# A change to a kernel

A Trainium2 kernel in raw Bass. Each change is traced through the code before it is run; then its result is given, and at the end why.

## The inputs

From the reference program:

~~~python
kernel_name = 'mk_seq_preln_d2_jaxref_r8_08bd29'
~~~

The reference program's inputs, by name, type and shape:

~~~text
L0_attn_x: float32 [4, 512, 128]
L0_attn_w_qkv: float32 [128, 384]
L0_attn_scale: float32 [16, 1, 1]
L0_attn_w_out: float32 [128, 128]
L0_attn_b_out: float32 [128]
L0_ffn_router_w: float32 [128, 16]
L0_ffn_router_b: float32 [16]
L0_ffn_w1: float32 [16, 128, 256]
L0_ffn_b1: float32 [16, 256]
L0_ffn_w2: float32 [16, 256, 128]
L0_ffn_b2: float32 [16, 128]
L1_attn_W_attn: float32 [3072, 128]
L1_attn_b_attn: float32 [3072]
L1_attn_W_proj: float32 [128, 1024]
L1_attn_b_proj: float32 [128]
L1_ffn_w_router: float32 [128, 8]
L1_ffn_w1: float32 [8, 128, 512]
L1_ffn_b1: float32 [8, 512]
L1_ffn_w2: float32 [8, 512, 128]
L1_ffn_b2: float32 [8, 128]
~~~

## The kernel

This version passes the check below. Parts that the changes do not touch are left out, as marked.

~~~python
import math
from contextlib import ExitStack
import numpy as np
import concourse.bass as bass
from concourse import mybir
F32 = mybir.dt.float32
F32R = mybir.dt.float32r
I32 = mybir.dt.int32
BF16 = mybir.dt.bfloat16
U32 = mybir.dt.uint32
ALU = mybir.AluOpType
ACT = mybir.ActivationFunctionType
AX = mybir.AxisListType
P = 128
# ... lines 15 to 25 left out
    for sem in sems:
        eng.sem_inc(sem, LEAD)
class Steps:
    def __init__(self, it, per, before=0, per_trip=None):
# ... lines 30 to 32 left out
    def count(self, ins):
        self.n += 1
    def done(self, n=None):
# ... lines 36 to 38 left out
def build(nc, a, out):
    B, N, C = a["x"].shape
    NT = N // P
    T = B * NT
    H = 16
    D1 = a["wv1"].shape[1] // H
# ... lines 45 to 47 left out
    E0, _, I0 = a["w1_0"].shape
    E1 = a["w_all1"].shape[0]
    I1 = (a["w_all1"].shape[2] - 1) * P // (2 * P + 1)
    with ExitStack() as ctx:
        def sb(name, shape, dt=F32):
            return ctx.enter_context(nc.sbuf_tensor(name, shape, dt))
        def sem(name):
            return ctx.enter_context(nc.semaphore(name))
# ... lines 56 to 73 left out
        b1t0 = sb("b1t0", [P, E0 * I0 // P])
        psum = ctx.enter_context(nc.psum_tensor("psum", [P, 8, 512], F32))
        banks = [psum[:, i, :] for i in range(8)]
        attn_weights = [
            None,
            [None, None, None, sb("wo1", [P, H * D1 // P, C])],
        ]
        wq1_hi = sb("wq1_hi", [P, H // 2, P], F32R)
        wk1_hi = sb("wk1_hi", [P, H // 2, P], F32R)
        wv1_hi = sb("wv1_hi", [P, H * D1], F32R)
        w_loaded = [sem("w_loaded0"), sem("w_loaded1")]
        wq1_lo = sb("wq1_lo", [P, H // 2, P], F32R)
# ... lines 86 to 91 stand in the diff
                sp.dma_start(dst[:], a[f"{name}{layer}"]).then_inc(w_loaded[layer], 16)
        x_loaded = sem("x_loaded")
        const_loaded = sem("const_loaded")
        scales_loaded = sem("scales_loaded")
        scales_ready = sem("scales_ready")
        consts = sem("consts")
        passed = sem("passed")
        vacant = sem("vacant")
        SLOTS_L1 = ((T * P - E1) // 256 + E1) * 256
        sorted_x = nc.dram_tensor("sorted_x", [SLOTS_L1, 2 * C + 2], F32)
        shares = nc.dram_tensor("shares", [T * P // 512, E0, 512], F32)
# ... lines 103 to 110 left out
        with nc.Block() as block:
            @block.sync
            def _(sp):
# ... lines 114 to 141 left out
        class Routing:
            def __init__(self, at):
                def sbt(name, shape, dt=F32):
                    return at.enter_context(nc.sbuf_tensor(f"r0_{name}", shape, dt))
                def s_(name):
                    return at.enter_context(nc.semaphore(f"r0_{name}"))
# ... lines 148 to 164 left out
                self.comb = sbt("comb", [P, B, E0, NT])
                self.comb_t = sbt("comb_t", [E0 * NT, B, P])
                self.share = sbt("share", [P, 2, B, N])
                self.w1s = sbt("w1s", [P, 2, I0])
                self.w2s = sbt("w2s", [P, 2, I0 // P, C])
                self.w1_hi = sbt("w1_hi", [P, 2, I0], F32R)
# ... lines 171 to 179 stand in the diff
                self.shifted = s_("shifted")
                self.router_exp = s_("router_exp")
                self.comb_ready = s_("comb_ready")
                self.comb_stored = s_("comb_stored")
                self.share_in = [s_("share_even"), s_("share_odd")]
                self.weights = [s_("weights_even"), s_("weights_odd")]
                self.w_split = s_("w_split")
                self.steps = 0
            def count(self, ins):
                self.steps += 1
            def tiles(self, q):
                return range(q * NT, (q + 1) * NT), slice(q * NT, (q + 1) * NT)
            def dve_stats(self, dve, q):
                tiles, ts = self.tiles(q)
                for t in tiles:
                    self.count(dve.bn_stats(self.st[:, t, :], x_tok[:, t, :]).then_inc(self.step, 1))
            def dve_aggr(self, dve, q):
                tiles, ts = self.tiles(q)
                dve.wait_ge(self.step, self.steps)
                for t in tiles:
# ... lines 200 to 209 stand in the diff
                pool.wait_ge(self.var_ready, q + 1)
                n = q * 9
                if q == 0:
                    pool.memset(self.power[:], -0.5).then_inc(self.root_step, 1)
                    pool.wait_ge(self.root_step, 1)
                n += 1
                pool.tensor_tensor(y, v, self.power[:], ALU.pow).then_inc(self.root_step, 1)
                for k in range(2):
                    pool.wait_ge(self.root_step, n + 4 * k + 1)
                    pool.tensor_tensor(z, y, y, ALU.mult).then_inc(self.root_step, 1)
                    pool.wait_ge(self.root_step, n + 4 * k + 2)
                    pool.tensor_tensor(z, z, v, ALU.mult).then_inc(self.root_step, 1)
                    pool.wait_ge(self.root_step, n + 4 * k + 3)
                    pool.tensor_scalar(z, z, -0.5, 1.5, ALU.mult, ALU.add).then_inc(self.root_step, 1)
                    pool.wait_ge(self.root_step, n + 4 * k + 4)
                    pool.tensor_tensor(y, y, z, ALU.mult).then_inc(self.root_step, 1)
            def pool_norm(self, pool, q):
                tiles, ts = self.tiles(q)
                pool.wait_ge(self.root_step, (q + 1) * 9 + 1)
                for i, t in enumerate(tiles):
                    ins = pool.tensor_scalar(self.xn[:, i, :], x_tok[:, t, :], self.mv[:, t, 0:1], self.rs[:, t:t + 1],
                                             ALU.subtract, ALU.mult)
# ... lines 232 to 240 stand in the diff
                ins.then_inc(self.xn_ready, 1)
            def dve_high(self, dve, q):
                cols = slice(q * N, (q + 1) * N)
                dve.tensor_copy(self.xt_hi[:, cols], self.xt[:]).then_inc(self.xt_split, 1)
            def dve_low(self, dve, q):
                cols = slice(q * N, (q + 1) * N)
                dve.wait_ge(self.xt_split, 2 * q + 1)
                dve.tensor_tensor(self.xt_lo[:, cols], self.xt[:], self.xt_hi[:, cols].bitcast(F32),
                                  ALU.subtract).then_inc(self.xt_split, 1)
            def dve_logits(self, dve, q, bank):
                _, ts = self.tiles(q)
                return dve.tensor_tensor(self.lg[:, ts, :], bank[:, 0:NT * E0].rearrange("p (t e) -> p t e", e=E0),
                                         rb0[:].unsqueeze(1).to_broadcast([P, NT, E0]), ALU.add)
            def dve_shift(self, dve, q):
                _, ts = self.tiles(q)
                self.count(dve.memset(self.pr[:, ts, E0:], 2.0).then_inc(self.step, 1))
                self.count(dve.tensor_reduce(self.mx[:, ts], self.lg[:, ts, :], AX.X, ALU.max).then_inc(self.step, 1))
                dve.wait_ge(self.step, self.steps)
                dve.tensor_tensor(self.lg[:, ts, :], self.lg[:, ts, :], self.mx[:, ts].unsqueeze(2).to_broadcast([P, NT, E0]),
                                  ALU.subtract).then_inc(self.shifted, 1)
            def act_exp(self, act, q):
                _, ts = self.tiles(q)
                act.wait_ge(self.shifted, q + 1)
                act.activation(self.pr[:, ts, 0:E0], self.lg[:, ts, :], ACT.Exp).then_inc(self.router_exp, 1)
            def dve_largest(self, dve, q):
                tiles, ts = self.tiles(q)
# ... lines 267 to 305 left out
        def attention0(R):
            UNITS = 4
            PER = H // UNITS
            NU = B * UNITS
            ITEMS = PER * NT
            NS = NU * ITEMS
# ... lines 312 to 315 left out
            SPLITS = 12
            D0 = C // H
            def fills_at(s):
# ... lines 319 to 323 left out
                if p == 1 and u == 3 and b + 1 < B:
# ... lines 325 to 327 left out
                if p == 5 and u == 1 and b < B:
# ... lines 329 to 331 left out
                if p == 11 and U + 1 < NU:
# ... lines 333 to 343 stand in the diff
                return out
            NSTEP = NS + 3 * ITEMS
# ... lines 346 to 356 left out
            with ExitStack() as at:
                def sbt(name, shape, dt=F32):
                    return at.enter_context(nc.sbuf_tensor(f"{name}_0", shape, dt))
                def s_(name):
# ... lines 361 to 367 stand in the diff
                sd = sbt("sd", [P, T])
                rs = sbt("rs", [P, T])
                xn = sbt("xn", [P, NT, C])
                xb = sbt("xb", [P, N])
# ... lines 372 to 376 left out
                high = sbt("high", [P, 2, N], F32R)
# ... lines 378 to 389 left out
                s_bank = banks[0:4]
                e_bank = banks[4:6]
                o_bank = banks[6]
# ... lines 393 to 472 left out
                def pe_mask(pe, a):
                    U, j = divmod(a, ITEMS)
                    i, g = divmod(j, PER)
                    K = P * (i + 1)
# ... lines 477 to 482 left out
                def pe_score(pe, a):
                    U, j = divmod(a, ITEMS)
                    i, g = divmod(j, PER)
                    K = P * (i + 1)
                    rows = slice(32 * g, 32 * g + 32)
                    pe.matmul(s_bank[a % 4][:, 0:K], q1[rows, U % 2, i * P:K], kst[rows, U % 3, 0:K], start=False, stop=True,
                              skip_group_check=True).then_inc(scored, 1)
                def pe_shift(pe, c):
                    U, j = divmod(c, ITEMS)
                    kb, g = divmod(j, PER)
                    W = N - P * kb
                    rows = slice(32 * g, 32 * g + 32)
# ... lines 495 to 500 left out
                def pe_pv(pe, r):
# ... lines 502 to 508 left out
                    for g in range(PER):
                        mm_ = pe.matmul(o_bank[32 * g:32 * g + VW, kb * P:N], v_aug[:, b % 2, kb, PER * u + g, :],
# ... lines 511 to 516 stand in the diff
                    for use in FIRST:
                        pe_fill(pe, use)
                    for s0 in range(0, NSTEP, 2):
                        both = (s0, s0 + 1)
                        for s in both:
                            if s < NS:
                                pe_mask(pe, s)
                        for s in both:
                            if s < NS:
                                pe_score(pe, s)
                            if LAG <= s < NS + LAG:
                                pe_shift(pe, s - LAG)
                        for s in both:
                            if s >= PV_LAG and (s - PV_LAG) % NT == 0 and s - PV_LAG < NS:
# ... lines 531 to 536 stand in the diff
                        c.count(dve.bn_stats(st[:, i, :], x_tok[:, i, :]).then_inc(dve_step, 1))
                    dve.wait_ge(dve_step, c.done())
                    for i in tiles:
                        c.count(dve.bn_aggr(mv[:, i, :], st[:, i, :]).then_inc(dve_step, 1))
                    dve.wait_ge(dve_step, c.done())
                    dve.tensor_scalar(ve[:, t], mv[:, t, 1], EPS, None, ALU.add).then_inc(var_ready, 1)
                def dve_invert_root(dve, c, part, t, done=None):
                    dve.wait_ge(root_ready, part + 1)
                    c.count(dve.reciprocal(rs[:, t], sd[:, t]).then_inc(dve_step, 1))
# ... lines 546 to 594 left out
                def dve_route(dve, s):
                    b, l = divmod(s, UNITS * ITEMS)
                    if 1 <= b < B:
                        if l == 48:
                            R.dve_stats(dve, b - 1)
# ... lines 600 to 620 stand in the diff
                    i, g = divmod(j, PER)
                    K = P * (i + 1)
# ... lines 623 to 625 left out
                    dve.tensor_reduce(top[:, U % 2, i, g:g + 2], psum[:, a % 4:a % 4 + 2, 0:K], AX.X, ALU.max).then_inc(reduced, 1)
                def dve_program(dve):
# ... lines 628 to 641 left out
                    for s in range(NSTEP + 1):
                        for use in fills_at(s - 1) if s else []:
                            if use[0] in BY_DVE:
                                dve_drain(dve, use)
# ... lines 646 to 651 stand in the diff
                def act_drain(act, use):
                    kind, n = use
# ... lines 654 to 657 left out
                    elif kind == "q":
                        if n:
                            act.wait_ge(f_dve, dve_no["q", n - 1])
                        ins = act.activation(high[:, 0, :], bank[:], ACT.Identity, bias=zero[:],
# ... lines 662 to 684 left out
                def act_exp(act, c):
                    j = c % ITEMS
                    W = N - P * (j // PER)
                    act.wait_ge(shifted, c + 2)
                    if c >= PR:
                        act.wait_ge(pv_done, (c - PR) // PER + 1)
                    act.activation(pT[:, c % PR:c % PR + 2, 0:W], psum[:, 4:6, 0:W], ACT.Exp).then_inc(exped, 1)
# ... lines 692 to 696 left out
                def act_program(act):
# ... lines 698 to 703 left out
                    for s in range(NSTEP + 1):
# ... lines 705 to 707 left out
                        if LAG <= s < NS + LAG and s % 2 == 0:
                            act_exp(act, s - LAG)
                        if s >= PV_LAG and (s - PV_LAG) % ITEMS == ITEMS - PER:
                            U = (s - PV_LAG) // ITEMS
                            if U < NU:
                                act_out(act, U)
# ... lines 714 to 719 stand in the diff
                    pool.tensor_scalar(bq[:], scale_in[:], rowmask[:, 1:2], None, ALU.mult).then_inc(scales_ready, 1)
                    pool.tensor_scalar(bqs[:], bqk_in[:, 0, :], -1.0 / math.sqrt(D1), None,
                                       ALU.mult).then_inc(scales_ready, 1)
# ... lines 723 to 746 left out
                def pool_norm(pool, b):
# ... lines 748 to 750 left out
                    for i in range(NT):
                        t = b * NT + i
                        ins = pool.tensor_scalar(xn[:, i, :], x_tok[:, t, :], mv[:, t, 0:1], rs[:, t:t + 1],
                                                 ALU.subtract, ALU.mult)
                    ins.then_inc(xn_ready, 1)
                def pool_rows(pool, U):
                    rows = mm[:, U % 2, :, :].rearrange("p i (g w) -> p i g w", w=32)
                    pool.wait_ge(reduced, ITEMS // 2 * (U + 1))
                    if U >= 2:
                        pool.wait_ge(filled, fill_no["m", U - 2] + 1)
                    pool.tensor_copy(rows[:, :, :, 24].bitcast(F32R), top[:, U % 2]).then_inc(m_high, 1)
                    pool.wait_ge(m_high, U + 1)
                    pool.tensor_tensor(rows[:, :, :, 25], top[:, U % 2], rows[:, :, :, 24],
# ... lines 764 to 779 stand in the diff
                def pool_program(pool):
                    pool_scales(pool)
# ... lines 782 to 784 left out
                    for r in range(NU * NT):
                        if r == 0:
                            pool_rows(pool, 0)
# ... lines 788 to 803 stand in the diff
                    for u in range(2):
                        pool.wait_ge(R.weights[u], 32)
                        R.split_one(pool, u, u, 0)
                        R.split_one(pool, u, u, 1)
                with nc.Block() as block:
                    @block.sync
                    def _(sp):
# ... lines 811 to 821 stand in the diff
                    @block.tensor
                    def _(pe):
                        pe_program(pe)
                    @block.vector
                    def _(dve):
                        dve_program(dve)
                    @block.scalar
                    def _(act):
                        act_program(act)
                    @block.gpsimd
                    def _(pool):
                        pool_program(pool)
        def attention1():
# ... lines 835 to 837 left out
            NS = B * SLOTS1
            KEEP = max(1, int(N * 0.2)) - 1
            PAD = -KEEP % 8
# ... lines 841 to 844 left out
            WOFF = [OFF[i] + PAD * i for i in range(NT)]
# ... lines 846 to 900 left out
            with ExitStack() as at:
                def sbt(name, shape, dt=F32):
                    return at.enter_context(nc.sbuf_tensor(f"{name}_1", shape, dt))
                def s_(name):
                    return at.enter_context(nc.semaphore(f"{name}_1"))
# ... lines 906 to 970 left out
                def pe_fill(pe, use):
# ... lines 972 to 996 left out
                    elif kind == "rs":
                        K = P * (j + 1)
# ... lines 999 to 1023 left out
                def pe_score(pe, n):
                    b, i, p = place(n)
                    K = P * (i + 1)
# ... lines 1027 to 1029 left out
                    for h in range(2):
                        rows = slice(64 * h, 64 * h + 64)
                        pe.matmul(s_bank[h][:, 0:K], q_sb[rows, b % 2, p, i * P:K], k_sb[rows, b % 2, p, 0:K],
                                  start=True, stop=True).then_inc(scored, 1)
                def pe_turn(pe, n):
                    _, i, _ = place(n)
# ... lines 1036 to 1043 left out
                def pe_pv(pe, n):
# ... lines 1045 to 1050 left out
                    bank = o_bank[n // 4 % 2]
                    cols = slice(p % 4 * P, p % 4 * P + P)
                    for kb in range(i + 1):
                        for h in range(2):
                            c = (2 * p + h) * D1
                            mm = pe.matmul(bank[64 * h:64 * h + 64, cols], v_sb[:, b % 2, kb, c:c + D1],
                                           pt[:, (2 * n + h) % 4, kb * P:(kb + 1) * P],
# ... lines 1058 to 1064 stand in the diff
                    for n in range(NSTEP):
                        if n < NS:
                            pe_score(pe, n)
                        if TURN_LAG <= n < NS + TURN_LAG:
                            pe_turn(pe, n - TURN_LAG)
                        if PV_LAG <= n < NS + PV_LAG:
# ... lines 1071 to 1098 left out
                def dve_drain(dve, use):
# ... lines 1100 to 1104 left out
                    elif kind == "rs":
                        K = P * (j + 1)
                        ins = dve.scalar_tensor_tensor(out=rl[:, OFF[j]:OFF[j] + K], in0=bank[:, 0:K], scalar=0.0,
                                                       in1=rneg[:, N - K:N], op0=ALU.min, op1=ALU.mult)
                    elif kind == "dec":
                        K = P * (j + 1)
# ... lines 1111 to 1144 left out
                def dve_bias(dve, n, h):
                    b, i, p = place(n)
                    K = P * (i + 1)
# ... lines 1148 to 1159 left out
                def dve_program(dve):
                    for i in range(NT):
                        K = WOFF[i] + P * (i + 1)
# ... lines 1163 to 1197 left out
                def act_root(act, part, t):
                    act.wait_ge(var_ready, part + 1)
                    act.activation(sd[:, t], ve[:, t], ACT.Sqrt).then_inc(root_ready, 1)
# ... lines 1201 to 1216 left out
                def act_exp(act, n, h):
                    _, i, _ = place(n)
                    K = P * (i + 1)
                    k = (2 * n + h) % PR
                    act.wait_ge(biased, 2 * n + h + 1)
                    act.activation(probs[:, k, 0:K], probs[:, k, 0:K], ACT.Exp, bias=rowmin[:, k:k + 1], scale=-1.0,
                                   accum_out=rsum[:, k:k + 1]).then_inc(exped, 1)
                def act_copy(act, n, h):
                    _, i, _ = place(n)
                    K = P * (i + 1)
# ... lines 1227 to 1259 left out
                def pool_penalty(pool, t):
                    b, i = divmod(t, NT)
                    K = P * (i + 1)
# ... lines 1263 to 1274 left out
                def pool_norm(pool, n):
                    _, i, _ = place(n)
                    K = P * (i + 1)
# ... lines 1278 to 1304 left out
                with nc.Block() as block:
                    @block.tensor
                    def _(pe):
                        pe_program(pe)
                    @block.vector
                    def _(dve):
                        dve_program(dve)
                    @block.scalar
                    def _(act):
                        act_program(act)
                    @block.gpsimd
                    def _(pool):
                        pool_program(pool)
        def experts0(R):
            E, I, TOPK = E0, I0, 4
            NF = I // P
            HB = 4
            LOOK = 3
            CH = T * P // 512
            TC = T // CH
            UNITS = E * CH
            LAST = CH - 1
            w1d, w2d = a["w1_0"], a["w2_0"]
            with ExitStack() as at:
                def sbt(name, shape, dt=F32):
                    return at.enter_context(nc.sbuf_tensor(f"m0_{name}", shape, dt))
                def s_(name):
                    return at.enter_context(nc.semaphore(f"m0_{name}"))
# ... lines 1333 to 1339 stand in the diff
                xt_ready = s_("xt_ready")
# ... lines 1341 to 1351 stand in the diff
                y_ready = s_("y_ready")
                y_back = s_("y_back")
                h_bank = banks[0:4]
                o_bank = banks[4:8]
                OPENING = [(e, e, k) for e in range(2) for k in range(LAST)] + [(e, e, LAST) for e in range(2)]
                def unit(t, n):
                    if isinstance(t, int) and t == 0 and n < len(OPENING):
                        return (n, *OPENING[n], n % HB)
# ... lines 1360 to 1362 left out
                def pe_first(pe, t, m):
                    n, e, u, k, s = unit(t, m)
                    if k == 0:
                        pe.wait_ge(R.w_split, e * 4 + 2)
                    if isinstance(e, int) and e == 0 and k == LAST:
                        pe.wait_ge(R.xt_split, 2 * CH)
                    cols = slice(k * 512, (k + 1) * 512)
                    for f in range(NF):
                        pe.wait_ge(hid_full, LEAD + n * NF + f - 3)
                        bank = h_bank[(s * NF + f) % 4]
                        rows = slice(f * P, (f + 1) * P)
                        pe.matmul(bank[:], R.w1_hi[:, u, rows], R.xt_hi[:, cols], start=True, stop=False)
                        pe.matmul(bank[:], R.w1_lo[:, u, rows], R.xt_hi[:, cols], start=False, stop=False)
                        pe.matmul(bank[:], R.w1_hi[:, u, rows], R.xt_lo[:, cols], start=False,
                                  stop=True).then_inc(hidden, 1)
# ... lines 1378 to 1398 left out
                def pe_logits_last(pe):
                    pe.wait_ge(xt_ready, 1)
                    for i in range(TC):
                        mm = pe.matmul(o_bank[LAST][:, i * E:(i + 1) * E], R.xt[:, i * P:(i + 1) * P], rw0[:],
                                       start=True, stop=True)
                    mm.then_inc(logits, 1)
                def pe_comb_last(pe):
                    pe.wait_ge(R.comb_ready, CH)
                    pe.wait_ge(biased, 1)
# ... lines 1408 to 1413 left out
                def pe_back(pe, k):
                    pe.wait_ge(y_ready, k + 1)
                    if k == 0:
                        pe.wait_ge(hid_full, LEAD + UNITS * NF)
                    for i in range(TC):
                        cols = slice(i * P, (i + 1) * P)
                        mm = pe.transpose(h_bank[k][:, cols], y[:, k, cols], ident[:])
                    mm.then_inc(y_back, 1)
                def pe_pair(pe, t, last):
# ... lines 1423 to 1440 stand in the diff
                        pe_pair(pe, t, False)
# ... lines 1442 to 1444 left out
                def dve_scale(dve, t, m):
                    n, e, u, k, s = unit(t, m)
# ... lines 1447 to 1454 stand in the diff
                                      ALU.mult).then_inc(scaled, 1)
                def dve_low(dve, t, m):
                    n, e, u, k, s = unit(t, m)
                    dve.wait_ge(rounded, n + 1)
                    dve.tensor_tensor(hid_lo[:, s, :, :], hid[:, s, :, :], hid_hi[:, s, :, :].bitcast(F32),
                                      ALU.subtract).then_inc(lo_ready, 1)
                def dve_pair(dve, t, last):
                    for m in range(2 * CH):
                        if not last or m + 2 < 2 * CH:
                            dve_scale(dve, t, m + 2)
                        if not last or m + 1 < 2 * CH:
# ... lines 1466 to 1471 stand in the diff
                                R.dve_shares(dve, LAST)
# ... lines 1473 to 1476 left out
                def dve_program(dve):
# ... lines 1478 to 1494 stand in the diff
                        dve_pair(dve, t, False)
# ... lines 1496 to 1506 stand in the diff
                                       bias=b1t0[:, bass.ds(e * NF + f, 1)]).then_inc(hid_full, 1)
                def act_round(act, t, m):
                    n, e, u, k, s = unit(t, m)
                    act.wait_ge(scaled, n + 1)
                    act.wait_ge(expert_out, LEAD + n + 1 - HB)
                    apart(act, passed)
                    act.activation(hid_hi[:, s, :, :], hid[:, s, :, :], ACT.Copy).then_inc(rounded, 1)
                def act_pair(act, t, last):
                    for m in range(2 * CH):
                        if not last or m + 1 < 2 * CH:
                            act_round(act, t, m + 1)
# ... lines 1518 to 1537 stand in the diff
                        act_pair(act, t, False)
                    act_pair(act, E // 2 - 1, True)
                    for k in range(CH):
                        act.wait_ge(expert_out, LEAD + UNITS - CH + k + 1)
                        act.activation(y[:, k, :], o_bank[k][:], ACT.Copy).then_inc(y_ready, 1)
                DONE = [max(n for n, (e, _, _) in enumerate(OPENING) if e == u) + 1 for u in range(2)]
                def pool_split(pool, e, u, t, done):
                    pool.wait_ge(R.weights[u], 32 * (t + 1))
                    pool.wait_ge(hidden, done * NF)
                    R.split_one(pool, e, u, 0)
# ... lines 1548 to 1553 stand in the diff
                        for u in range(2):
                            e = t * 2 + u
                            pool_split(pool, e, u, t, (e - 1) * CH)
                def sp_weights(sp, t, u):
                    e = bass.ds(t * 2 + 2 + u, 1)
# ... lines 1559 to 1564 stand in the diff
                    sp.dma_start(R.share[:, u, :, :], shares[:, e, :].rearrange("q e n -> (q e) n").partition_broadcast(P)).then_inc(R.share_in[u], 16)
                def sp_program(sp):
# ... lines 1567 to 1577 stand in the diff
                        for u in range(2):
                            sp_weights(sp, t, u)
                            sp_share(sp, t, u, (t * 2 + u + 1) * CH)
                with nc.Block() as block:
                    @block.sync
                    def _(sp):
                        sp_program(sp)
                    @block.tensor
                    def _(pe):
                        pe_program(pe)
                    @block.vector
                    def _(dve):
                        dve_program(dve)
                    @block.scalar
                    def _(act):
                        act_program(act)
                    @block.gpsimd
                    def _(pool):
                        pool_program(pool)
        def experts1():
            E, I, NF = E1, I1, I1 // P
            BLK = 256
# ... lines 1600 to 1602 left out
            CH = T * P // 512
            TC = T // CH
# ... lines 1605 to 1608 left out
            WD = 8
            ROW = 2 * I + NF + 1
            LEADT = 8
            out_rows = out.rearrange("b n c -> (b n) c")
            with ExitStack() as at:
                def sbt(name, shape, dt=F32):
                    return at.enter_context(nc.sbuf_tensor(f"s_{name}", shape, dt))
                def s_(name):
                    return at.enter_context(nc.semaphore(f"s_{name}"))
# ... lines 1618 to 1685 left out
                def pe_first(pe, b):
                    pe.wait_ge(weights[b % WD], 16 * (b // WD + 1))
                    pe.wait_ge(x_ready, b + 1)
                    if b >= 2:
                        pe.wait_ge(hid_ready, NF * (b - 1))
                    for f in range(NF):
                        cols = slice(f * P, (f + 1) * P)
                        half = slice(f % 2 * BLK, (f % 2 + 1) * BLK)
                        mm = pe.matmul(h_bank[2 * (b % 2) + f // 2][:, half], wb[:, b % WD, cols], x_t[:, b % 2, :],
                                       start=True, stop=True)
                        if f % 2:
                            mm.then_inc(hidden, 1)
# ... lines 1698 to 1889 left out
                def act_hidden(act, b):
                    u = b % 2
                    if b >= 2:
                        act.wait_ge(expert_out, b - 1)
                    for f in range(NF):
                        half = slice(f % 2 * BLK, (f % 2 + 1) * BLK)
                        act.wait_ge(hidden, b * NF // 2 + f // 2 + 1)
                        act.activation(hid[:, u, f, :], h_bank[2 * u + f // 2][:, half], ACT.Relu,
                                       bias=wb[:, b % WD, 2 * I + f:2 * I + f + 1]).then_inc(hid_ready, 1)
# ... lines 1899 to 2000 left out
    H = i["L0_attn_scale"].shape[0]
    d0 = C // H
    D1 = i["L1_attn_W_attn"].shape[0] // 3 // H
    def four(w):
        rows = np.repeat(w.reshape(C, 4, 4, 1, d0), 4, axis=3)
# ... lines 2006 to 2028 left out
    E, _, F = i["L0_ffn_w1"].shape
# ... lines 2030 to 2033 left out
    E, _, F = i["L1_ffn_w1"].shape
# ... lines 2035 to 2045 left out
~~~

## The check

Each version is built for the chip and then run in the instruction-level simulator with its race detector on. The run must end, and the outputs must be finite and agree with the reference within bounds. A version can fail by a data race, a semaphore race, a deadlock, NaN or inf, wrong values, a read of memory that it has not written, or a refusal by the build. The simulator fills memory that was never written with NaN and refuses most reads of bytes that still belong to an earlier tile.

## Change 1, to the kernel above

~~~diff
--- before.py
+++ after.py
@@ -86,6 +86,7 @@
         wk1_lo = sb("wk1_lo", [P, H // 2, P], F32R)
         wv1_lo = sb("wv1_lo", [P, H * D1], F32R)
         w1_high = sem("w1_high")
+        raw_loaded = sem("raw_loaded")
         w1_split = sem("w1_split")
         def load_attention(sp, layer):
             for dst, name in zip(attn_weights[layer], ("wq", "wk", "wv", "wo")):
@@ -171,9 +172,12 @@
                 self.w1_lo = sbt("w1_lo", [P, 2, I0], F32R)
                 self.w2_hi = sbt("w2_hi", [P, 2, I0 // P, C], F32R)
                 self.w2_lo = sbt("w2_lo", [P, 2, I0 // P, C], F32R)
+                self.hid = sbt("hid", [P, 4, I0 // P, 512])
+                self.hidden = s_("hidden")
+                self.hid_full = s_("hid_full")
+                self.scaled = s_("scaled")
                 self.step = s_("step")
                 self.var_ready = s_("var_ready")
-                self.root_ready = s_("root_ready")
                 self.root_step = s_("root_step")
                 self.xn_ready = s_("xn_ready")
                 self.xt_split = s_("xt_split")
@@ -200,10 +204,6 @@
                     self.count(dve.bn_aggr(self.mv[:, t, :], self.st[:, t, :]).then_inc(self.step, 1))
                 dve.wait_ge(self.step, self.steps)
                 dve.tensor_scalar(self.ve[:, ts], self.mv[:, ts, 1], EPS, None, ALU.add).then_inc(self.var_ready, 1)
-            def act_root(self, act, q):
-                _, ts = self.tiles(q)
-                act.wait_ge(self.var_ready, q + 1)
-                act.activation(self.sd[:, ts], self.ve[:, ts], ACT.Sqrt).then_inc(self.root_ready, 1)
             def pool_root(self, pool, q):
                 _, ts = self.tiles(q)
                 v, y, z = self.ve[:, ts], self.rs[:, ts], self.sd[:, ts]
@@ -232,9 +232,7 @@
                 ins.then_inc(self.xn_ready, 1)
             def dve_norm(self, dve, q):
                 tiles, ts = self.tiles(q)
-                dve.wait_ge(self.root_ready, 1)
-                self.count(dve.reciprocal(self.rs[:, ts], self.sd[:, ts]).then_inc(self.step, 1))
-                dve.wait_ge(self.step, self.steps)
+                dve.wait_ge(self.root_step, (q + 1) * 9 + 1)
                 for i, t in enumerate(tiles):
                     ins = dve.tensor_scalar(self.xn[:, i, :], x_tok[:, t, :], self.mv[:, t, 0:1], self.rs[:, t:t + 1],
                                             ALU.subtract, ALU.mult)
@@ -333,11 +331,11 @@
                     out.append(("k", U + 1))
                 if p == 9 and u == 2 and 1 <= b <= B:
                     out.append(("out", b - 1))
-                if p == 1 and u == 0 and 2 <= b <= B:
+                if p == 5 and u == 0 and 2 <= b <= B:
                     out.append(("xr", b - 2))
                 if p == 9 and u == 0 and 2 <= b <= B:
                     out.append(("lg", b - 2))
-                if p == 5 and u == 2 and 2 <= b <= B:
+                if p == 13 and u == 2 and 2 <= b < B or p == 5 and u == 2 and b == B:
                     out.append(("ct", b - 2))
                 if p == 15 and 2 <= U < NU + 2:
                     out.append(("o", U - 2))
@@ -361,7 +359,7 @@
                     return at.enter_context(nc.semaphore(f"{name}_0"))
                 wq, wk, wv, wo = attn_weights[0] = [sbt("wq", [P, 4, P]), sbt("wk", [P, 4, P]), sbt("wv", [P, C]),
                                                     sbt("wo", [P, 1, C])]
-                attn_weights[1][:3] = [sbt("wq1", [P, H // 2, P]), sbt("wk1", [P, H // 2, P]), sbt("wv1", [P, H * D1])]
+                raw = sbt("raw", [P, H * D1])
                 st = sbt("st", [P, T, 6])
                 mv = sbt("mv", [P, T, 2])
                 ve = sbt("ve", [P, T])
@@ -511,6 +509,26 @@
                                         pT[:, (PER * r + g) % PR, 0:N - kb * P], start=(kb == 0), stop=(kb == NT - 1),
                                         skip_group_check=True)
                     mm_.then_inc(pv_done, 1)
+                UNIT_AT = {282: (0, 0), 286: (0, 1), 288: (1, 0), 296: (1, 1)}
+                def pe_unit(pe, n, f):
+                    if f == 0:
+                        pe.wait_ge(reduced, NS // 2)
+                        pe.wait_ge(R.w_split, 2)
+                        pe.wait_ge(R.xt_split, 2 * n + 2)
+                    bank, rows, cols = s_bank[2 * n + f], slice(f * P, (f + 1) * P), slice(n * N, (n + 1) * N)
+                    pe.matmul(bank[:], R.w1_hi[:, 0, rows], R.xt_hi[:, cols], start=True, stop=False)
+                    pe.matmul(bank[:], R.w1_lo[:, 0, rows], R.xt_hi[:, cols], start=False, stop=False)
+                    pe.matmul(bank[:], R.w1_hi[:, 0, rows], R.xt_lo[:, cols], start=False, stop=True).then_inc(R.hidden, 1)
+                def act_unit(act, n, f):
+                    act.wait_ge(R.hidden, 2 * n + f + 1)
+                    act.activation(R.hid[:, n, f, :], s_bank[2 * n + f][:], ACT.Gelu,
+                                   bias=b1t0[:, f:f + 1]).then_inc(R.hid_full, 1)
+                def dve_unit(dve, n):
+                    dve.wait_ge(R.share_in[0], 16 * (n + 1))
+                    dve.wait_ge(R.hid_full, 2 * n + 2)
+                    h = R.hid[:, n, :, :]
+                    dve.tensor_tensor(h, h, R.share[:, 0, n, :].unsqueeze(1).to_broadcast([P, I0 // P, N]),
+                                      ALU.mult).then_inc(R.scaled, 1)
                 def pe_program(pe):
                     pe.wait_ge(w_loaded[0], 64)
                     pe.wait_ge(preset, PRESETS)
@@ -531,6 +549,8 @@
                                 pe_pv(pe, (s - PV_LAG) // NT)
                             for use in fills_at(s):
                                 pe_fill(pe, use)
+                        if s0 in UNIT_AT:
+                            pe_unit(pe, *UNIT_AT[s0])
                 def dve_stats(dve, c, tiles):
                     t = slice(tiles[0], tiles[-1] + 1)
                     for i in tiles:
@@ -600,21 +620,21 @@
                         if l == 50:
                             R.dve_aggr(dve, b - 1)
                     if 2 <= b <= B:
-                        if l == 4:
+                        late = 0 if b == B else 12
+                        if l == 16:
                             dve.wait_ge(f_act, act_no["xr", b - 2])
                             R.dve_high(dve, b - 2)
-                        if l == 6:
-                            R.dve_low(dve, b - 2)
-                        if l == 16:
                             dve.wait_ge(f_dve, dve_no["lg", b - 2])
                             R.dve_shift(dve, b - 2)
+                        if l == 18:
+                            R.dve_low(dve, b - 2)
                         if l == 20:
                             R.dve_largest(dve, b - 2)
-                        if l == 32:
+                        if l == 20 + late:
                             R.dve_taken(dve, b - 2)
-                        if l == 34:
+                        if l == 22 + late:
                             R.dve_chosen(dve, b - 2)
-                        if l == 36:
+                        if l == 24 + late:
                             R.dve_shares(dve, b - 2)
                 def dve_max(dve, a):
                     U, j = divmod(a, ITEMS)
@@ -646,6 +666,8 @@
                         if s < NS and s % 2 == 0:
                             dve_max(dve, s)
                         dve_route(dve, s)
+                        if s == 292:
+                            dve_unit(dve, 0)
                 def act_root(act, part, t):
                     act.wait_ge(var_ready, part + 1)
                     act.activation(sd[:, t], ve[:, t], ACT.Sqrt).then_inc(root_ready, 1)
@@ -714,6 +736,8 @@
                         b, l = divmod(s, UNITS * ITEMS)
                         if 2 <= b <= B and l == 18:
                             R.act_exp(act, b - 2)
+                        if s in (283, 288, 292):
+                            act_unit(act, *{283: (0, 0), 288: (0, 1), 292: (1, 0)}[s])
                 def pool_scales(pool):
                     pool.wait_ge(scales_loaded, 16 * len(SCALE_LOADS))
                     pool.tensor_scalar(sq[:], scale_in[:], rowmask[:, 0:1], None, ALU.mult).then_inc(scales_ready, 1)
@@ -764,16 +788,17 @@
                                        ALU.subtract).then_inc(m_ready, 1)
                 def pool_split(pool, n):
                     part, q = divmod(n, SPLITS // 3)
-                    hi = (wq1_hi, wk1_hi, wv1_hi)[part]
-                    lo = (wq1_lo, wk1_lo, wv1_lo)[part]
-                    raw = attn_weights[1][part]
+                    hi, lo = ((wq1_hi, wq1_lo), (wk1_hi, wk1_lo), (wv1_hi, wv1_lo))[part]
+                    W = H * D1 * 3 // SPLITS
+                    raw_c = raw[:, q * W:(q + 1) * W]
                     if part < 2:
-                        cols = slice(q * (H // 2) // (SPLITS // 3), (q + 1) * (H // 2) // (SPLITS // 3))
+                        heads = slice(q * W // P, (q + 1) * W // P)
+                        hi_c, lo_c = hi[:, heads, :], lo[:, heads, :]
+                        raw_c = raw_c.rearrange("p (h d) -> p h d", d=P)
                     else:
-                        cols = slice(q * H * D1 // (SPLITS // 3), (q + 1) * H * D1 // (SPLITS // 3))
-                    if n == 0:
-                        pool.wait_ge(w_loaded[1], 64)
-                    hi_c, lo_c, raw_c = (t[:, cols] if part == 2 else t[:, cols, :] for t in (hi, lo, raw))
+                        hi_c, lo_c = hi[:, q * W:(q + 1) * W], lo[:, q * W:(q + 1) * W]
+                    if q == 0:
+                        pool.wait_ge(raw_loaded, 16 * (part + 1))
                     pool.tensor_copy(hi_c, raw_c).then_inc(w1_high, 1)
                     pool.wait_ge(w1_high, n + 1)
                     pool.tensor_tensor(lo_c, raw_c, hi_c.bitcast(F32), ALU.subtract).then_inc(w1_split, 1)
@@ -788,16 +813,16 @@
                         if r % NT == NT - 2 and r // NT + 1 < NU:
                             pool_rows(pool, r // NT + 1)
                         pool_clear(pool, r)
-                        if r % 4 == 2 and r >= 8 and r // 4 - 2 < SPLITS:
+                        if r % 4 == 1 and r >= 8 and r // 4 - 2 < SPLITS:
                             pool_split(pool, r // 4 - 2)
                         if r % (UNITS * NT) == 4 and r // (UNITS * NT) + 1 < B:
                             b = r // (UNITS * NT) + 1
                             pool_norm(pool, b)
                             pool_bias_x(pool, b)
                         b, k = divmod(r, UNITS * NT)
-                        if 1 <= b < B and k == 6:
+                        if 1 <= b < B and k == 7:
                             R.pool_root(pool, b - 1)
-                        if 1 <= b < B and k == 7:
+                        if 1 <= b < B and k == 8:
                             if b >= 2:
                                 pool.wait_ge(filled, fill_no["xr", b - 2] + 1)
                             R.pool_norm(pool, b - 1)
@@ -811,11 +836,16 @@
                         load_attention(sp, 0)
                         for dst, src in CONST_LOADS:
                             sp.dma_start(dst[:], src).then_inc(const_loaded, 16)
-                        load_attention(sp, 1)
+                        sp.dma_start(attn_weights[1][3][:], a["wo1"]).then_inc(w_loaded[1], 16)
                         for u in range(2):
                             sp.dma_start(R.w1s[:, u, :], a["w1_0"][u]).then_inc(R.weights[u], 16)
                             sp.dma_start(R.w2s[:, u, :, :],
                                          a["w2_0"][u].rearrange("(f p) c -> p f c", p=P)).then_inc(R.weights[u], 16)
+                        for part, name in enumerate(("wq1", "wk1", "wv1")):
+                            if part:
+                                sp.wait_ge(w1_split, SPLITS // 3 * part)
+                            w = a[name] if part == 2 else a[name].rearrange("c h d -> c (h d)")
+                            sp.dma_start(raw[:], w).then_inc(raw_loaded, 16)
                         for q in range(B - 1):
                             sp.wait_ge(f_act, act_no["ct", q])
                             R.sp_shares(sp, q)
@@ -1058,7 +1088,7 @@
                                            start=(kb == 0), stop=(kb == i), skip_group_check=True)
                     mm.then_inc(pv_done, 1)
                 def pe_program(pe):
-                    pe.wait_ge(w_loaded[1], 64)
+                    pe.wait_ge(w_loaded[1], 16)
                     pe.wait_ge(w1_split, 12)
                     for use in FIRST:
                         pe_fill(pe, use)
@@ -1333,7 +1363,7 @@
                 comb_e = sbt("comb_e", [E, CH, 512])
                 b2_e = sbt("b2_e", [E, C])
                 y = sbt("y", [P, CH, 512])
-                hid = sbt("hid", [P, HB, NF, 512])
+                hid, hidden, hid_full, scaled = R.hid, R.hidden, R.hid_full, R.scaled
                 hid_hi = sbt("hid_hi", [P, HB, NF, 512], F32R)
                 hid_lo = sbt("hid_lo", [P, HB, NF, 512], F32R)
                 xnt_ready = s_("xnt_ready")
@@ -1341,11 +1371,9 @@
                 logits = s_("logits")
                 biased = s_("biased")
                 comb_turned = s_("comb_turned")
+                share_part = [s_("share_part_even"), s_("share_part_odd")]
                 comb_copied = s_("comb_copied")
                 comb_back = s_("comb_back")
-                hidden = s_("hidden")
-                hid_full = s_("hid_full")
-                scaled = s_("scaled")
                 rounded = s_("rounded")
                 lo_ready = s_("lo_ready")
                 expert_out = s_("expert_out")
@@ -1423,18 +1451,17 @@
                     for m in range(2 * CH):
                         if not last or m + LOOK < 2 * CH:
                             pe_first(pe, t, m + LOOK)
+                        if isinstance(t, int) and t == 0 and m == 0:
+                            pe_logits_last(pe)
                         pe_second(pe, t, m)
-                        if isinstance(t, int) and t == 0 and m == 1:
+                        if isinstance(t, int) and t == 0 and m == 2:
                             pe_comb_last(pe)
                         if isinstance(t, int) and t == 1 and m < CH:
                             pe_bias(pe, m)
                 def pe_program(pe):
                     lead(pe, (expert_out,))
-                    pe_first(pe, 0, 0)
+                    pe_first(pe, 0, 2)
                     pe_turn_last(pe)
-                    pe_first(pe, 0, 1)
-                    pe_logits_last(pe)
-                    pe_first(pe, 0, 2)
                     pe_pair(pe, 0, False)
                     pe_pair(pe, 1, False)
                     with pe.Fori(2, E // 2 - 1) as t:
@@ -1447,8 +1474,11 @@
                     loads = t + m // (2 * CH)
                     if isinstance(t, int) and t == 0 and m < len(OPENING):
                         dve.wait_ge(R.share_in[u], 16 * CH if k == LAST else 16 * LAST)
+                    elif isinstance(loads, int) and loads == 1:
+                        if k in (0, LAST):
+                            dve.wait_ge(share_part[u], 32 if k == LAST else 16)
                     elif k == 0:
-                        dve.wait_ge(R.share_in[u], 16 * CH + 16 * loads)
+                        dve.wait_ge(R.share_in[u], 16 * CH - 16 + 16 * loads)
                     dve.wait_ge(hid_full, LEAD + (n + 1) * NF)
                     h = hid[:, s, :, :]
                     dve.tensor_tensor(h, h, R.share[:, u, k, :].unsqueeze(1).to_broadcast([P, NF, 512]),
@@ -1466,6 +1496,14 @@
                             dve_low(dve, t, m + 1)
                         if isinstance(t, int) and t == 0:
                             if m == 0:
+                                dve.wait_ge(xt_ready, 1)
+                                R.dve_high(dve, LAST)
+                                R.dve_low(dve, LAST)
+                                dve.wait_ge(logits, 1)
+                                R.dve_logits(dve, LAST, o_bank[LAST]).then_inc(biased, 1)
+                                dve.wait_ge(biased, 1)
+                                R.dve_shift(dve, LAST)
+                            if m == 1:
                                 R.dve_largest(dve, LAST)
                                 R.dve_taken(dve, LAST)
                                 R.dve_chosen(dve, LAST)
@@ -1478,17 +1516,9 @@
                     lead(dve, (lo_ready,))
                     R.dve_stats(dve, LAST)
                     R.dve_aggr(dve, LAST)
+                    dve_scale(dve, 0, 1)
+                    dve_low(dve, 0, 0)
                     R.dve_norm(dve, LAST)
-                    dve_scale(dve, 0, 0)
-                    dve.wait_ge(xt_ready, 1)
-                    R.dve_high(dve, LAST)
-                    R.dve_low(dve, LAST)
-                    dve_scale(dve, 0, 1)
-                    dve.wait_ge(logits, 1)
-                    R.dve_logits(dve, LAST, o_bank[LAST]).then_inc(biased, 1)
-                    dve.wait_ge(biased, 1)
-                    R.dve_shift(dve, LAST)
-                    dve_low(dve, 0, 0)
                     dve_pair(dve, 0, False)
                     dve_pair(dve, 1, False)
                     with dve.Fori(2, E // 2 - 1) as t:
@@ -1496,11 +1526,11 @@
                     dve_pair(dve, E // 2 - 1, True)
                     for k in range(CH):
                         dve_back(dve, k)
-                def act_hidden(act, t, m):
+                def act_hidden(act, t, m, fs=range(NF)):
                     n, e, u, k, s = unit(t, m)
-                    for f in range(NF):
+                    for f in fs:
                         act.wait_ge(hidden, n * NF + f + 1)
-                        if f == 0:
+                        if f == fs[0]:
                             act.wait_ge(lo_ready, LEAD + n + 1 - HB)
                         apart(act, passed)
                         act.activation(hid[:, s, f, :], h_bank[(s * NF + f) % 4][:], ACT.Gelu,
@@ -1518,20 +1548,19 @@
                         if not last or m + LOOK < 2 * CH:
                             act_hidden(act, t, m + LOOK)
                         if isinstance(t, int) and t == 0:
-                            if m == 2:
+                            if m == 0:
+                                R.act_exp(act, LAST)
+                            if m == 3:
                                 act.wait_ge(comb_turned, 1)
                                 act.activation(R.comb_t[:, LAST, :], o_bank[LAST][0:E * TC, 0:P],
                                                ACT.Copy).then_inc(comb_copied, 1)
                 def act_program(act):
                     lead(act, (hid_full,))
-                    R.act_root(act, LAST)
-                    act_hidden(act, 0, 0)
+                    act_hidden(act, 0, 1, (1,))
+                    act_round(act, 0, 0)
+                    act_hidden(act, 0, 2)
                     act.wait_ge(xnt_ready, 1)
                     act.activation(R.xt[:], o_bank[LAST][:], ACT.Copy).then_inc(xt_ready, 1)
-                    act_hidden(act, 0, 1)
-                    R.act_exp(act, LAST)
-                    act_round(act, 0, 0)
-                    act_hidden(act, 0, 2)
                     act_pair(act, 0, False)
                     act_pair(act, 1, False)
                     with act.Fori(2, E // 2 - 1) as t:
@@ -1548,6 +1577,7 @@
                     pool.wait_ge(expert_out, LEAD + done)
                     R.split_one(pool, e, u, 1)
                 def pool_program(pool):
+                    R.pool_root(pool, LAST)
                     for u in range(2):
                         pool_split(pool, 2 + u, u, 1, DONE[u])
                     with pool.Fori(2, E // 2) as t:
@@ -1559,6 +1589,9 @@
                     sp.wait_ge(R.w_split, (t * 2 + u + 1) * 4)
                     sp.dma_start(R.w1s[:, u, :], w1d[e].rearrange("e p i -> p (e i)")).then_inc(R.weights[u], 16)
                     sp.dma_start(R.w2s[:, u, :, :], w2d[e].rearrange("e (f p) c -> p (e f) c", p=P)).then_inc(R.weights[u], 16)
+                def sp_share_part(sp, u, chunks, done):
+                    sp.wait_ge(scaled, done)
+                    sp.dma_start(R.share[:, u, chunks, :], shares[chunks, 2 + u].partition_broadcast(P)).then_inc(share_part[u], 16)
                 def sp_share(sp, t, u, done):
                     e = bass.ds(t * 2 + 2 + u, 1)
                     sp.wait_ge(scaled, done)
@@ -1567,11 +1600,13 @@
                     for u in range(2):
                         sp_weights(sp, 0, u)
                     sp.dma_start(b2_e[:], a["b2_0"]).then_inc(comb_back, 16)
+                    sp_share_part(sp, 0, slice(0, LAST), OPENING.index((0, 0, LAST - 1)) + 1)
                     sp.wait_ge(comb_copied, 1)
                     R.sp_shares(sp, LAST)
                     sp.dma_start(comb_e[:], shares[:, :, :].rearrange("q e n -> e q n")).then_inc(comb_back, 16)
+                    sp_share_part(sp, 1, slice(0, LAST), OPENING.index((1, 1, LAST - 1)) + 1)
                     for u in range(2):
-                        sp_share(sp, 0, u, DONE[u])
+                        sp_share_part(sp, u, slice(LAST, CH), DONE[u])
                     sp.dma_start(sorted_x[:, :].rearrange("(n p) w -> p n w", p=P),
                                  blank[:].unsqueeze(1).to_broadcast([P, SLOTS_L1 // P, 2 * C + 2])).then_inc(vacant, 16)
                     with sp.Fori(1, E // 2 - 1) as t:
~~~

### Trace

1. Hunks in order.
 - New semaphore `raw_loaded`.
 - `Routing` gains `hid` [P,4,I0/P,512] (NF=2 gives 16 KiB per partition) and `hidden`, `hid_full`, `scaled`; `root_ready` and `act_root` go.
 - `dve_norm` waits on `root_step`.
 - `fills_at`: "xr" moves p 1→5; "ct" moves to p 13 for b<B.
 - `wq1/wk1/wv1` staging becomes one `raw` [P,H*D1].
 - `UNIT_AT`, `pe_unit`, `act_unit`, `dve_unit` run expert units inside attention0 on `s_bank` 0..3.
 - `dve_route` is retimed.
 - `pool_split` takes `raw` in chunks; Pool calls shift to r%4==1 and k 7/8.
 - SP loads `raw` three times.
 - attention1 waits `w_loaded[1]` for 16.
 - experts0: shared `hid` and semaphores, `share_part`, a new opening order on every engine, and Pool `pool_root(LAST)`.

2. Sizes. UNIT_AT keys reach 296. ITEMS=PER*NT=4*4=16 when N=512, UNITS=4, so NS=64B. CH=T*P/512=B. `l = s % 64`, `NU=4B`. With B=4, NS=256 and NSTEP=304. UNIT_AT 282..296 are even and below 304, so every key is met by `range(0, NSTEP, 2)`. `{283,288,292}` is below 305. LAST=3.

3. `pe_unit` writes s_bank[2n+f], banks 0..3. The last score is s=255 into bank 255%4=3. The reader of scores is `dve_max` (waited with `reduced >= NS//2`=128, each reduction covering two items). Do fills use these banks at s≥282? Their bank is unprinted; `o_bank` is bank 6, so bank 7 remains for fills. Banks 0..3 are closed by the wait, since the max reads are their only printed readers.

4. Unit order. Units: (0,0) at 282, (0,1) at 286, (1,0) at 288, (1,1) at 296. `act_unit` at 283, 288, 292 covers (0,0), (0,1), (1,0) only. Is (1,1) dropped? experts0 starts with `act_hidden(act, 0, 1, (1,))`, giving f=1 of unit 1: `hidden >= 1*2+1+1 = 4`, the increment by `pe_unit(1,1)`. Its bank is `h_bank[(1*2+1)%4]`=3, the same as s_bank[3]. So the split is deliberate and covers all four.

5. `hid_full` arithmetic. In attention0, `dve_unit(0)` waits `hid_full >= 2`, no LEAD yet. Then act's `lead(act, (hid_full,))` adds LEAD to 3 earlier increments; act_hidden(0,1,(1,)) makes LEAD+4. `dve_scale(0,1)` waits LEAD+(1+1)*2=LEAD+4. Can LEAD from Act meet the wait in `dve_unit`? Act reaches `lead` only after attention0's Block, and DVE's `dve_unit` sits inside that Block; block boundaries separate them. `scaled` is 1 after unit 0; `act_round(0,0)` waits `scaled >= 1`, met.

6. `dve_scale(0,1)`: m=1 is OPENING[1]=(0,0,1), since OPENING is e0 k0..2, e1 k0..2, then (0,0,3),(1,1,3). Its share wait is 16*LAST=48 on share_in[0]. `dve_unit(0)` waits 16*(0+1)=16 and reads share[:,0,0]. Could 16 be met by a mixture of several share DMAs? `sp_shares` for q is left out, and the loop `sp.wait_ge(f_act, act_no["ct", q])` orders DMAs by q. Several DMAs of one semaphore in flight would make 16 partial; each q waits for a ct drain, and q=1's increments might come before q=0 completes only if the ct's fall close. ct q is drained about 64 steps apart, q=0 long before 292; the semaphore race depends on whether sp_shares waits its own stores (`comb_stored`). The stored-to-shares then load sequence for q+1 follows a wait on its own store, left out. At s=292 the q=2 ct is at b=4,u=2,p=5: s=256+32+5=293. So q=0 and q=1 loads were issued far earlier. By DVE's instruction at 292, does any wait make q=0's load known complete before q=1's starts? With q=1's +16 unordered with q=0's, the wait for 16 could formally be met by either. The preceding code waited for 16*LAST, all three. Does a race checker flag it? The interior of `sp_shares` decides, perhaps by a `share_in` wait; unseen. This stays a risk.

7. Operand `h = R.hid[:, n]`; broadcast of share to [P,2,512] matches the old `dve_scale` form and is legal for VectorE.

8. `xt_split`: pe_unit(n) waits `2n+2`: q=0 gives 2 and q=1 gives 4. dve_high(b-2) at l=16 and dve_low at l=18 for b=2,3,4: steps 144/146, 208/210, 272/274. So 4 is met at 210 and 6 at 274. `dve_low` waits 2q+1. The `pe.wait_ge(w_split, 2)` is fed by Pool's `R.split_one(pool,0,0,0)`, run at the end of Pool's program after `R.weights[u] >= 32`. Pool's loop ends at r=63, whose waits depend on reductions and PV up to r about 63. `pool_clear(r)` for late r may wait for exps or pv, which the PE must produce at late s. If Pool's loop needed PE steps beyond 282, PE at 282 would wait for Pool's split and form a cycle.

9. Test that cycle. `pool_clear` is left out. pT ring slots are PR in number, and `act_exp` waits for pv of an earlier r. PV of r sits at s = PV_LAG+4r; NSTEP = NS+3*ITEMS=304 bounds the lag. `act_out(U)` fires at (s−PV_LAG)%16==12, and "o" fill for U−2 at p=15, so U=15 drains at 17*16+15=287, implying PV of r=63 (offset 252) at s ≤ about 287, PV_LAG up to near 35. If PV 63 is at s≤286, an earlier PV, r=63−PR/4 or earlier, is at or below 282. The exps of r=63, c=252..255 from s=LAG+252, come before PV 63, and `act_exp`'s `pv_done` wait concerns only PV at least PR/4 groups earlier. That lies below 282 and closes the cycle in all but tiny rings.

10. DVE/Act cycle around 282. act_unit(0,0) at s=283 waits hidden 1 from PE 282; Act program order up to 283 feeds PE. PE at 283 (pair 282/283 ran before pe_unit). Act at 288 waits hidden 2 (PE end of pair 286/287), feasible. Act at 292 waits hidden 3 (PE pair 288). DVE at 292 waits hid_full 2 (Act 288) and share_in q=0, which needs only ct 0. The "ct" b=4 fill at 293 needs DVE `dve_shares` at l=24: s=280, before. "lg" b=4 is at 265 and xr at 261; at 272 dve_high waits f_act xr, and dve_shift waits f_dve lg. Forward-consistent. For b<B: taken at 32, shares at l=36, ct at u=2,p=13 → l=45. Good.

11. Raw reuse. SP's `w1_split >= 4*part` precedes each reload; the Pool's lo subtract, last reader, increments it, with the hi copy ordered by `w1_high`. Chunk W=H*D1*3/12=256 columns for H*D1=1024; heads q*2..q*2+2 match. SP then waits 4 and 8 before sp_shares(0). Splits occur at r=9,13,..; n=7 at r=37, n=8 at r=41; n=11 at r=53. shares(0) is issued after n=7. Pool waits raw n=8 at r=41, not on shares. No cycle. This delay also means q=0's and q=1's share transfers can be released close together: ct 0 (s=173) near r=37's PV time, ct 1 at 237; still separate.

12. Pool k changes: `pool_root` at k=7, r=23; R.dve_aggr at l=50 of b=1, s=114. Pool r=23 corresponds to about s=92+lag; `pool_norm` wait on fill xr b−2 at 64b+5 for b=3: s=197, Pool r=56, plausible. R.pool_root(LAST) in experts0 starts n=27; var_ready 4; root_step total 1+36=37, matched by dve_norm's `4*9+1`.

13. experts0 opening. `pe_first(0,2)` banks (4,5)%4=0,1, waits hid_full LEAD+4+f−3: LEAD+1 and LEAD+2. In act, lead on top of the 3 earlier increments supplies these. Banks 0,1 were read by Act in attention0. Then pe_turn_last needs DVE norm: DVE does dve_scale(0,1), dve_low(0,0) waits `rounded` 1 from act_round(0,0), which waits scaled 1 and `expert_out` LEAD−3; met. Act then act_hidden(0,2), xnt_ready. PE pair m=0: pe_first(0,3) waits hid_full LEAD+6+f−3, fine; logits_last needs xt_ready; pe_second(0) needs lo_ready. In the DVE pair m=0, `dve_scale(0,2)`, `dve_low(0,1)` needs act_round(0,1) in act_pair m=0, which needs scaled 2; met. Then Act act_hidden(0,3), R.act_exp needs shifted 4, DVE does shift after logits; no cycle. pe_comb_last at m=2 waits comb_ready 4 from DVE m==1; Act copies at m=3. OPENING unit 6 needs xt_split 8: pe_first m=3+3=6, after DVE's m=0 split. share_in 64 for unit 6 scale at DVE m=4: sp needs comb_copied at Act m=3, and sp_share_part(0) needs scaled 3. Act m=3 waits comb_turned from PE m=2. PE m=2's pe_second needs lo_ready 3 from DVE m=1. No cycle.

14. `share_part`: part 0 [0:3] after scaled 3; the next waits scaled DONE[0]=7 before slice 3. On u=0, 16 then 32: the second DMA is issued after scaled 7, while the wait for 16 by unit 8 (k=0) could be unordered with the second's increment unless ordered. Wait 16 can be met by part two's engine increments only if the first has not landed, and no printed SP wait names `share_part`. Is the first finished before scaled 7? Unit 6 scaling waits share_in 64, not share_part. This leaves open whether DMA one (issued after scaled 3) and DMA two (after scaled 7) may overlap on one semaphore, with the DVE wait at 16. The Trainium skill's DMA page warns of exactly two DMAs in flight sharing a semaphore. DVE waits 16 for k=0 at unit 8, right after unit 7; DMA two waits only for scaled 7, i.e. unit 6. So the increments are concurrent with the wait: a semaphore race. Old code waited for everything in one DMA, with share_in all complete first.

15. Can intermediate waits close it? SP between them waits comb_copied and `R.sp_shares(sp, LAST)` internals, on comb_stored and possibly share_in; none printed names share_part. For u=1: part one after scaled 6, part two after scaled 8, same pattern. By the time part two starts, part one has practically landed in the simulator for u=0, but u=1 has only two units between. A checker judging order rather than time would see +16 from either DMA able to meet `>= 16`. A SyncE queue FIFO treatment in the checker could accept it, and the passing code's share_in counts several DMAs likewise, but there 16*LAST waits take all.

16. Correction to weight: `w_loaded` and `const_loaded` use full totals; R.weights waits 32, the full pair. Only `share_in[0] >= 16` and `share_part >= 16` are partial waits, both new here. `raw_loaded >= 16*(part+1)` is ordered through w1_split. Partial waits are therefore the weak point. Whether the second increment being in flight with the wait is refused depends on same-queue treatment, which the Trainium skill denies: completion is not FIFO per issuing engine.

17. Weighing. No deadlock or value fault was found in the printed lines. The ranked fault is the partial wait on `share_part[u] >= 16` with a second DMA able to increment before it, and `share_in[0] >= 16` of the same sort. The forecast is a semaphore race, with a pass as the alternative if the race detector orders DMAs of one queue.

Verdict before the run: it fails with a semaphore race (chance of passing: 50 in 100).

### Result

The version passed the check. It also gave the right result on a Trainium2 chip.

## Why change 1 passed

A near version read memory that it had not written, or went out of bounds:

~~~text
RuntimeError: Attempt to read data for sbuf tensor r0_share (id: 51) accessed memory that's uninitialized
~~~

From that version to this one:

~~~diff
--- before.py
+++ after.py
@@ -1372,4 +1372,5 @@
                 biased = s_("biased")
                 comb_turned = s_("comb_turned")
+                share_part = [s_("share_part_even"), s_("share_part_odd")]
                 comb_copied = s_("comb_copied")
                 comb_back = s_("comb_back")
@@ -1476,7 +1477,7 @@
                     elif isinstance(loads, int) and loads == 1:
                         if k in (0, LAST):
-                            dve.wait_ge(R.share_in[u], 16 * CH + (32 if k == LAST else 16))
+                            dve.wait_ge(share_part[u], 32 if k == LAST else 16)
                     elif k == 0:
-                        dve.wait_ge(R.share_in[u], 16 * CH + 16 + 16 * loads)
+                        dve.wait_ge(R.share_in[u], 16 * CH - 16 + 16 * loads)
                     dve.wait_ge(hid_full, LEAD + (n + 1) * NF)
                     h = hid[:, s, :, :]
@@ -1591,5 +1592,5 @@
                 def sp_share_part(sp, u, chunks, done):
                     sp.wait_ge(scaled, done)
-                    sp.dma_start(R.share[:, u, chunks, :], shares[chunks, 2 + u].partition_broadcast(P)).then_inc(R.share_in[u], 16)
+                    sp.dma_start(R.share[:, u, chunks, :], shares[chunks, 2 + u].partition_broadcast(P)).then_inc(share_part[u], 16)
                 def sp_share(sp, t, u, done):
                     e = bass.ds(t * 2 + 2 + u, 1)
~~~

Parity 0's share semaphore was the place most easily broken. Unit 6, `(0, 0, LAST)`, waits `dve.wait_ge(R.share_in[u], 16 * CH if k == LAST else 16 * LAST)`. With `CH` 4, that 64 must mean all four chunk loads of the first expert's shares.

SP issues `sp_share_part(sp, 0, slice(0, LAST), ...)` as soon as `scaled` is 3. That is before `sp.wait_ge(comb_copied, 1)` and `R.sp_shares(sp, LAST)`, which brings chunk `LAST`. This version counts that early load on `share_part[u]`, so `R.share_in[0]` stays below 64 until chunk `LAST` has landed. The rule, from the code: a count proves a load only if every increment that it does not count is ordered after the wait or after the increments that it counts.

The near version incremented `R.share_in[u]` there. Three chunk loads plus the early reload made 64, and unit 6 read `R.share[:, 0, LAST, :]` before anything had written it. This fits the message's uninitialized `r0_share`; the message does not name the reader, so unit 6 is the likely one. Later waits lose the two part loads, hence `16 * CH - 16 + 16 * loads`: 80 at `loads` 2.

The early reload overwrites only chunks 0 to 2, after `OPENING.index((0, 0, LAST - 1)) + 1`, three scalings, has passed their last reads.

The trace in hindsight. Step 14 went wrong in calling the two part loads a semaphore race. Its sentence "Unit 6 scaling waits share_in 64, not share_part" is true, but it moves on without asking why the loads have a semaphore of their own. Counting `R.share_in[0]` as 48, then 64 only with `R.sp_shares(sp, LAST)`, would have shown the real risk closed.

Its finding, that `share_part[u]` at 16 might be met by the second part load, was raised to a forecast on formal order alone. The second load is issued only after `DONE[u]` scalings, `comb_copied` and the last chunk's shares; the detector reported nothing. The passing version still has that wait and `dve.wait_ge(R.share_in[0], 16 * (n + 1))`. The DMA page does warn about two DMAs in flight on one semaphore, and for parity 1 no printed line makes the first complete before the second is issued. The check and the chip run showed no fault there, which does not settle the chip on every schedule.

Step 16 is false where it says that only `share_in[0] >= 16` and `share_part >= 16` are partial waits. The waits for 48 and 64 on `R.share_in` are partial too, since later loads add to the same semaphore, and the wait for 64 is where the near version failed.

To carry over. When a change issues a later expert's load early, recount every wait on the semaphore it increments: if the early load can fill a total meant for a load not yet issued, a separate semaphore, with the later totals lowered by its increments, is one cure.
